# A change to a kernel

A Trainium2 kernel in raw Bass. Each change is traced through the code before it is run; then its result is given, and at the end why.

## The inputs

The reference program's inputs, by name, type and shape:

~~~text
x: float32 [32, 128, 512]
ctx_512: float32 [32, 128, 128]
g_xattn: float32 [1]
g_ffn: float32 [1]
L0_ffn_Wg1: float32 [8, 512]
L0_ffn_Wg2: float32 [8, 8]
L0_ffn_Wup: float32 [8, 256, 512]
L0_ffn_bup: float32 [8, 256]
L0_ffn_Wdown: float32 [8, 512, 256]
L0_ffn_bdown: float32 [8, 512]
~~~

## The kernel

This version passes the check below. Parts that the changes do not touch are left out, as marked.

~~~python
import concourse.bass as bass
from concourse import mybir
from contextlib import ExitStack
F32 = mybir.dt.float32
F32R = mybir.dt.float32r
BF16 = mybir.dt.bfloat16
I32 = mybir.dt.int32
U32 = mybir.dt.uint32
ALU = mybir.AluOpType
ACT = mybir.ActivationFunctionType
X_AXIS = mybir.AxisListType.X
P = 128
B, S, D = 32, 128, 512
KV, G, HD = 8, 4, 16
H = KV * G
E, HE = 8, 256
DC, HC = D // P, HE // P
# ... lines 18 to 24 stand in the diff
GROUPS = STAGES * E
KNOWN = 5
SURE = (KNOWN + 1) * E
PAIR = 2 * E
PAD = 64
REGION = B * S + P
ROWS = E * REGION
TILES = 2 * B + E - 1
EARLY = 2 * SEG[0] - (E - 1)
MIDDLE = 2 * SEG[KNOWN - 1]
PARTS = ((0, MIDDLE), (MIDDLE, TILES))
# ... lines 36 to 44 left out
O_LOAD, O_NORM, O_S, O_ST, O_OUT, O_GATE, O_ROUTE, O_SLOT = range(8)
# ... lines 46 to 50 left out
RING = 4
LOADS = 4
def valid(b, n=B):
    return not isinstance(b, int) or 0 <= b < n
def wait(eng, sem, value):
    if not isinstance(value, int) or value > 0:
        eng.wait_ge(sem, value)
# ... lines 58 to 62 left out
def level_of(m):
    return next(n for n in SEG if m < n)
# ... lines 65 to 75 left out
def block_kernel(nc, x_d, ctx_d, gx_d, gf_d, wg1_d, wg2_d, w_d, bup_d, bdn_d, out_d):
# ... lines 77 to 80 left out
    with top:
        def sb(name, shape, dt, stack=top):
            return stack.enter_context(nc.sbuf_tensor(name, shape, dt))
        def sem(name):
            return top.enter_context(nc.semaphore(name))
        slot_all = sb("slot_all", [P, 2 * B], F32)
        gap_all = sb("gap_all", [P, B], F32)
        filled = sb("filled", [P, (B + 1) * E], F32)
# ... lines 89 to 91 left out
        ident_f = sb("ident_f", [P, P], F32)
        tile_no = sb("tile_no", [P, 1], F32)
        e_no = sb("e_no", [P, E], F32)
# ... lines 95 to 116 left out
        v_aug = [sb(f"v_aug{i}", [P, KV * 32], F32, p1) for i in range(RING)]
        probs = sb("probs", [P, KV * G * S], F32, p1)
        o_sb = sb("o_sb", [P, G * S], F32, p1)
        nm_parts = sb("nm_parts", [P, D], BF16, p1)
# ... lines 121 to 123 left out
        tooth = sb("tooth", [P, PAIRS], F32, p1)
        parity = sb("parity", [P, 2], F32, p1)
        pick = [sb(f"pick{i}", [P, P], BF16, p1) for i in range(2)]
        ident_b = sb("ident_b", [P, P], BF16, p1)
        before = sb("before", [P, P], BF16, p1)
        ones_b = sb("ones_b", [P, P], BF16, p1)
# ... lines 130 to 157 left out
        cap = sb("cap", [P, GROUPS], F32, p1)
# ... lines 159 to 176 left out
        from_slot = sb("from_slot", [P, LEVELS * PAIR], F32, pt)
        back = sb("back", [P, LEVELS * PAIR], F32, pt)
        back_by = sb("back_by", [P, LEVELS * PAIR], F32, pt)
        shift = sb("shift", [P, 2 * B], F32, pt)
        newest = [sb(f"newest{i}", [P, PAD + GROUPS], F32, pt) for i in range(2)]
        cells = sb("cells", [P, (LEVELS - 1) * 2 * GAP * PAIR], F32, pt)
        pt.close()
        r_in += [sb(f"r_in{i}", [P, D], F32, p2) for i in range(1, RRING)]
        y1 = [sb(f"y1_{i}", [P, D], F32, p2) for i in range(YRING)]
        y2 = [sb(f"y2_{i}", [P, D], F32, p2) for i in range(YRING)]
        p2.close()
        p12.close()
        s_ps = top.enter_context(nc.psum_tensor("s_ps", [P, 2 * HALF], F32))
        st_ps = top.enter_context(nc.psum_tensor("st_ps", [P, 2 * HALF], F32))
        bank_q, bank_a, bank_b, bank_c = (top.enter_context(nc.psum_tensor(f"bank_{n}", [P, 512], F32)) for n in "qabc")
        bank = [s_ps[:, 0:512], s_ps[:, 512:1024], st_ps[:, 0:512], st_ps[:, 512:1024],
# ... lines 193 to 199 stand in the diff
        w_loaded = sem("w_loaded")
        w_hi_done, w_lo_done = sem("w_hi_done"), sem("w_lo_done")
        n_stats, n_mv, n_ve, n_rs, n_done = (sem(f"n_{n}") for n in ("stats", "mv", "ve", "rs", "done"))
        v_done, parity_done, pick_done = sem("v_done"), sem("parity_done"), sem("pick_done")
        qt_done, kt_done, qt_copied, kt_copied = sem("qt_done"), sem("kt_done"), sem("qt_copied"), sem("kt_copied")
        s_done, max_done = sem("s_done"), sem("max_done")
        nm_hi, nm_lo, nmt_done, nmt_copied = sem("nm_hi"), sem("nm_lo"), sem("nmt_done"), sem("nmt_copied")
        st_done = [sem(f"st_done{i}") for i in range(2)]
        exp_done = [sem(f"exp_done{i}") for i in range(2)]
        pv_done, o_copied, on_done = sem("pv_done"), sem("o_copied"), sem("on_done")
        rden_done, att_done, res_done = (sem(n) for n in ("rden_done", "att_done", "res_done"))
        res_stored = [sem(f"res_stored{i}") for i in range(2)]
        o_stats, o_mv, o_ve, o_rs, z_done = (sem(n) for n in ("o_stats", "o_mv", "o_ve", "o_rs", "z_done"))
        zt_done, zt_copied, lg1_done, th_done, lg2_done, lg_copied = (
            sem(n) for n in ("zt_done", "zt_copied", "lg1_done", "th_done", "lg2_done", "lg_copied"))
        top_done, idx_done, idxf_done, masks_done, m12_done, gap_done = (
            sem(n) for n in ("top_done", "idx_done", "idxf_done", "masks_done", "m12_done", "gap_done"))
        rank_done, pos_done, run_done, slot_done, sloti_done, slotall_done = (
            sem(n) for n in ("rank_done", "pos_done", "run_done", "slot_done", "sloti_done", "slotall_done"))
        scattered = [sem(f"scattered{i}") for i in range(RING)]
        bup_loaded, bdn_loaded, late_half, late_done = (
            sem(n) for n in ("bup_loaded", "bdn_loaded", "late_half", "late_done"))
        tab_step, zero_done, ends_done, pads_done, exp2_done, coef_step, rows_done = (
            sem(n) for n in ("tab_step", "zero_done", "ends_done", "pads_done", "exp2_done", "coef_step", "rows_done"))
        tab_in = [sem(f"tab_in{i}") for i in range(2)]
        tile_loaded = [sem(f"tile_loaded{i}") for i in range(RING)]
        ft_done, zh_done, zl_done, up_done, u_done, tanh_done, h_done = (
            sem(n) for n in ("ft_done", "zh_done", "zl_done", "up_done", "u_done", "tanh_done", "h_done"))
        ht_done, hh_done, hl_done, dn_done, y_done = (sem(n) for n in ("ht_done", "hh_done", "hl_done", "dn_done", "y_done"))
        y_stored = [sem(f"y_stored{i}") for i in range(2)]
        held = [sem(f"held{i}") for i in range(1)]
        y1_loaded = [sem(f"y1_loaded{i}") for i in range(YRING)]
        y2_loaded = [sem(f"y2_loaded{i}") for i in range(YRING)]
        r_loaded = [sem(f"r_loaded{i}") for i in range(RRING)]
        mix1, scaled, mix2 = sem("mix1"), sem("scaled"), sem("mix2")
        stored = [sem(f"stored{i}") for i in range(RRING)]
# ... lines 236 to 246 left out
        def _(sp):
            def first_tiles():
                for b in range(SEG[0] - RING, SEG[0]):
# ... lines 250 to 254 left out
            def step(s, u):
                if s == SOLO:
                    sp.wait_ge(pv_done, 2 * B)
                    sp.wait_ge(on_done, 2 * B)
                    sp.dma_start(bdn[:, :], bdn_d.to_broadcast([P, E * D])).then_inc(bdn_loaded, 16)
# ... lines 260 to 266 left out
                b, p = s - O_OUT, (u - O_OUT) % 2
# ... lines 268 to 279 left out
                if s == SOLO - 2:
# ... lines 281 to 285 left out
                    sp.dma_start(bup[:, :], bup_d.to_broadcast([P, E * HE])).then_inc(bup_loaded, 16)
# ... lines 287 to 303 left out
            for s in range(TSTEPS):
# ... lines 305 to 313 left out
                if valid(t, TILES):
                    sp.wait_ge(y_done, t + 1)
                    sp.dma_start(y_d[t * P:(t + 1) * P, :], y_sb[p][:, :]).then_inc(y_stored[p], 16)
                if s == 6:
                    scattered_all(sp)
                    sp.wait_ge(pads_done, 16 * E)
                    load_tile(EARLY)
                if 6 <= s < 6 + RING - 1:
# ... lines 322 to 328 stand in the diff
                            sp.wait_ge(res_stored[b % 2], ring2(b, b % 2))
                    load_residual(s - 20)
                for m in mixed_at(s - 3):
                    store_mixed(m)
                for m in mixed_at(s - 6):
                    if m + RRING < B:
                        load_residual(m + RRING)
            for q in range(RRING):
                sp.wait_ge(stored[q], 16 * len(range(q, B, RRING)))
        @block.gpsimd
        def _(pool):
            g = nc.gpsimd
            def hold(i, n):
# ... lines 342 to 379 stand in the diff
                ins.then_inc(tab_step, 1)
            def then(ins):
                step_of(ins)
                pool.wait_ge(tab_step, link[0])
            def tiles_up(caps, counts):
                then(g.tensor_scalar(caps, counts, 1.0 / P, 0.5 - 0.5 / P, ALU.mult, ALU.add))
                then(g.tensor_scalar(caps, caps, UP, None, ALU.add))
                then(g.tensor_scalar(caps, caps, -UP, None, ALU.add))
            def count_tiles(lo, hi):
                if lo == 0:
                    then(g.tensor_tensor(cap[:, 0:E], filled[:, SEG[0] * E:(SEG[0] + 1) * E], filled[:, 0:E],
                                         ALU.subtract))
# ... lines 392 to 400 stand in the diff
                        by_stage(cap, at, hi),
                        filled[:, first:first + (hi - at) * GAP * E].rearrange("p (j n) -> p j n", j=hi - at)[:, :, 0:E],
                        bases(hi - at), ALU.subtract))
            def add_up(t, n, down):
                while n > down:
                    n //= 2
                    then(g.tensor_tensor(t[..., 0:n], t[..., 0:n], t[..., n:2 * n], ALU.add))
            def sum_step(i, far, n):
                then(g.tensor_tensor(scan[1 - i][:, PAD:PAD + n], scan[i][:, PAD:PAD + n],
                                     scan[i][:, PAD - far:PAD + n - far], ALU.add))
            def highest_yet(a, b, pad, n, far):
                while far < n:
                    here, there = a[:, pad:pad + n], b[:, pad:pad + n]
                    then(g.tensor_tensor(there, a[:, pad - far:pad + n - far], here, ALU.subtract))
                    then(g.tensor_scalar(there, there, 0.0, None, ALU.max))
                    then(g.tensor_tensor(there, there, here, ALU.add))
                    a, b, far = b, a, 2 * far
                return a[:, pad:pad + n]
            def table(i, n):
                size = (SURE, GROUPS)[i]
                full = 1 << (size - 2).bit_length()
                lo, hi = PARTS[i]
                stages = size // E
                tend = scan[1][:, PAD:PAD + size]
                if n == 0:
                    count_tiles(*((0, KNOWN + 1), (KNOWN + 1, STAGES))[i])
                if n == 1:
                    at = cap[:, (0, SURE)[i]:size]
                    then(g.tensor_scalar(at, at, 1.0 / P, 0.5 - 0.5 / P, ALU.mult, ALU.add))
                    then(g.tensor_scalar(at, at, UP, None, ALU.add))
                    then(g.tensor_scalar(at, at, -UP, None, ALU.add))
                if n == 2:
# ... lines 433 to 435 left out
                    step_of(g.tensor_copy(scan[0][:, PAD:PAD + E], cap[:, 0:E]))
                    then(g.tensor_tensor(scan[0][:, PAD + E:PAD + size], cap[:, E:size], cap[:, 0:size - E],
                                         ALU.subtract))
# ... lines 439 to 444 left out
                if n == 5:
                    then(g.tensor_tensor(row0[:, 0:size], cap[:, 0:size], tend, ALU.subtract))
                    then(g.tensor_scalar(row0[:, 0:size], row0[:, 0:size], float(P), None, ALU.mult))
                    then(g.tensor_tensor(by_stage(row0, 0, stages), by_stage(row0, 0, stages), bases(stages), ALU.add))
                if n == 6:
                    then(g.tensor_tensor(drop[:, 0:size - 1], row0[:, 1:size], row0[:, 0:size - 1], ALU.subtract))
                    then(g.memset(over[:, size - 1:full], 0.0))
                    then(g.tensor_scalar(over[:, 0:size - 1], tend[:, 0:size - 1], tile_no[:, 0:1], None, ALU.is_le))
                if n == 7:
                    then(g.tensor_tensor(over[:, 0:size - 1], over[:, 0:size - 1], drop[:, 0:size - 1], ALU.mult))
                    add_up(over, full, 8)
                if n == 8:
                    add_up(over, 8, 1)
                    then(g.tensor_scalar(tile_row[:, :], tile_no[:, :], float(P), row0[:, 0:1], ALU.mult, ALU.add))
                    then(g.tensor_tensor(tile_row[:, :], tile_row[:, :], over[:, 0:1], ALU.add))
                    if i == 1:
                        then(g.tensor_scalar(tile_sum[:, :], tile_no[:, :], tend[:, GROUPS - 1:GROUPS], None,
                                             ALU.is_lt))
                        then(g.tensor_tensor(tile_row[:, :], tile_row[:, :], tile_sum[:, :], ALU.mult))
                if n == 9:
                    then(g.tensor_copy(col_r[:, :], tile_row[:, :]))
                    g.dma_start(tab_r[0:1, lo:hi], col_r[lo:hi, :]).then_inc(tab_in[i], 16)
                    then(g.tensor_scalar(over[:, 0:E], filled[:, 0:E], tile_row[:, 0:1], None, ALU.is_le))
                if n == 10:
                    add_up(over, E, 1)
                    then(g.tensor_scalar(over[:, 0:1], over[:, 0:1], -1.0, None, ALU.add))
                    then(g.tensor_copy(col_e[:, :], over[:, 0:1]))
                    g.dma_start(tab_e[0:1, lo:hi], col_e[lo:hi, :]).then_inc(tab_in[i], 16)
            def by_stage(t, lo=0, hi=STAGES):
                return t[:, lo * E:hi * E].rearrange("p (j e) -> p j e", e=E)
            def bases(n):
                return filled[:, 0:E].unsqueeze(1).to_broadcast([P, n, E])
            def newest_tiles():
# ... lines 478 to 481 left out
                step_of(g.tensor_copy(first[:, 0:E], cap[:, 0:E]))
                then(g.tensor_tensor(first[:, E:GROUPS], cap[:, E:GROUPS], cap[:, 0:GROUPS - E], ALU.subtract))
                then(g.tensor_scalar(first, first, 0.0, None, ALU.is_gt))
                then(g.tensor_tensor(first, first, tend, ALU.mult))
                then(g.tensor_tensor(low[:, :], cap[:, :], highest_yet(newest[0], newest[1], PAD, GROUPS, E),
                                     ALU.subtract))
                then(g.tensor_scalar(low[:, :], low[:, :], float(P), None, ALU.mult))
                then(g.tensor_tensor(by_stage(low), by_stage(low), bases(STAGES), ALU.add))
            def pairs_of(t):
                return t[:, :].rearrange("p (j e c) -> p j e c", e=E, c=2)
            def ways_back():
                step_of(g.tensor_copy(pairs_of(from_slot)[:, :, :, 0], bases(LEVELS)))
                then(g.tensor_scalar(pairs_of(from_slot)[:, :, :, 1], by_stage(cap, 0, LEVELS), float(P), None, ALU.mult))
                step_of(g.tensor_copy(pairs_of(back)[:, :, :, 0], by_stage(low, 0, LEVELS)))
                step_of(g.tensor_copy(pairs_of(back)[:, :, :, 1], by_stage(row0, 1)))
                then(g.tensor_tensor(pairs_of(from_slot)[:, :, :, 1], pairs_of(from_slot)[:, :, :, 1], bases(LEVELS),
                                     ALU.add))
                then(g.tensor_tensor(back_by[:, 1:LEVELS * PAIR], back[:, 1:LEVELS * PAIR],
                                     back[:, 0:LEVELS * PAIR - 1], ALU.subtract))
                then(g.tensor_copy(back_by[:, :].rearrange("p (j c) -> p j c", c=PAIR)[:, :, 0],
                                   back[:, :].rearrange("p (j c) -> p j c", c=PAIR)[:, :, 0]))
            def rows_of(lo, hi):
                first, last = (SEG[lo - 1] if lo else 0), SEG[hi - 1]
                nj, each = hi - lo, 2 * (last - first) // (hi - lo)
                cols = slice(2 * first, 2 * last)
                c = cells[:, 0:nj * each * PAIR].rearrange("p (j n c) -> p j n c", j=nj, c=PAIR)
                def per_level(t):
                    return (t[:, lo * PAIR:hi * PAIR].rearrange("p (j c) -> p j c", c=PAIR).unsqueeze(2)
                            .to_broadcast([P, nj, each, PAIR]))
                then(g.tensor_tensor(
                    c, slot_all[:, cols].rearrange("p (j n) -> p j n", j=nj).unsqueeze(3).to_broadcast(
                        [P, nj, each, PAIR]), per_level(from_slot), ALU.subtract))
                then(g.tensor_scalar(c, c, 0.0, None, ALU.is_ge))
                then(g.tensor_tensor(c, c, per_level(back_by), ALU.mult))
                add_up(c, PAIR, 1)
                then(g.tensor_tensor(shift[:, cols].rearrange("p (j n) -> p j n", j=nj),
                                     slot_all[:, cols].rearrange("p (j n) -> p j n", j=nj), c[:, :, :, 0],
                                     ALU.subtract))
                g.tensor_copy(rows_all[:, cols], shift[:, cols]).then_inc(rows_done, 1)
            def step(s, u):
                b0 = s - O_LOAD
                b1 = s - O_NORM
                b5, p5_, q5 = s - O_GATE, (u - O_GATE) % 2, (u - O_GATE) % RING
                b7, q7 = s - O_SLOT, (u - O_SLOT) % RING
                if valid(b1):
                    pool.wait_ge(w_hi_done, b1 + 1)
                    g.tensor_tensor(w_lo[:, bass.ds(b1 * WCHUNK, WCHUNK)], wst[:, :],
                                    w_hi[:, bass.ds(b1 * WCHUNK, WCHUNK)].bitcast(F32),
                                    ALU.subtract).then_inc(w_lo_done, 1)
                if valid(b5):
                    pool.wait_ge(res_loaded[p5_], ring2(b5, p5_))
                    pool.wait_ge(att_done, 2 * b5 + 2)
                    g.tensor_tensor(x_res[p5_][:, :], x_res[p5_][:, :], z[q5][:, :], ALU.add).then_inc(res_done, 1)
                    if TAB0 <= s < TAB0 + 11:
                        if s == TAB0:
                            pool.wait_ge(run_done, SEG[KNOWN - 1])
                        table(0, s - TAB0)
                    pool.wait_ge(o_mv, b5 + 1)
                    g.tensor_tensor(ve_o[:, :], mv_o[:, 1:2], eps[:, :], ALU.add).then_inc(o_ve, 1)
# ... lines 541 to 544 left out
                    hold(0, b7)
                    for j in range(2):
                        g.indirect_dma_start(
                            out=slots_d, out_offset=bass.IndirectOffsetOnAxis(ap=slot_i[q7][:, j:j + 1], axis=0),
                            in_=z[q7][:, :], in_offset=None).then_inc(scattered[q7], 16)
                if valid(b0):
                    pool.wait_ge(n_mv, b0 + 1)
                    wait(pool, n_done, b0)
# ... lines 553 to 558 stand in the diff
                    g.memset(r_in[0][:, :], 0.0).then_inc(zero_done, 1)
            pipeline(step, STEPS, RING)
            pool.wait_ge(run_done, B)
            for n in range(11):
                table(1, n)
            pool.wait_ge(slotall_done, B)
            scattered_all(pool)
            for b in range(B - 2, B):
                pool.wait_ge(res_stored[b % 2], ring2(b, b % 2))
# ... lines 568 to 574 stand in the diff
            def gather(m, n):
                for j, (y, done, read) in enumerate(((y2, y2_loaded, mix1), (y1, y1_loaded, mix2))):
                    if m - YRING < LATE:
                        wait(pool, read, m - YRING + 1)
                    else:
                        pool.wait_ge(late_done, m - YRING - LATE + 1)
                    g.indirect_dma_start(out=y[m % YRING][:, :], out_offset=None,
                                         in_=y_d[0:tiles_through(n) * P, :],
                                         in_offset=bass.IndirectOffsetOnAxis(
                                             ap=rows_all[:, 2 * m + 1 - j:2 * m + 2 - j], axis=0)
                                         ).then_inc(done[m % YRING], 16)
            for s in range(TSTEPS):
                for m in mixed_at(s - 2):
                    if m >= LATE:
                        continue
                    pool.wait_ge(r_loaded[m % RRING], 16 * (m // RRING + 1))
                    pool.wait_ge(mix1, m + 1)
                    g.tensor_tensor(r_in[m % RRING][:, :], r_in[m % RRING][:, :], y1[m % YRING][:, :],
# ... lines 593 to 599 stand in the diff
        @block.scalar
        def _(act):
            a = nc.scalar
            act.dma_start(gates_raw[:, 0:1], gx_d.rearrange("(a n) -> a n", a=1).to_broadcast([P, 1])).then_inc(const_dma, 16)
            act.dma_start(gates_raw[:, 1:2], gf_d.rearrange("(a n) -> a n", a=1).to_broadcast([P, 1])).then_inc(const_dma, 16)
# ... lines 605 to 613 stand in the diff
                a.activation(th_sb[:, :], bank_c[0:E, 0:S], ACT.Tanh).then_inc(th_done, 1)
            def gate_rows(b):
                act.wait_ge(zt_done, b + 1)
                wait(act, lg1_done, b)
                a.activation(z_t[:, :], bank_c[:, :], ACT.Copy).then_inc(zt_copied, 1)
            def step(s, u):
                b1, p1_, r1 = s - O_NORM, (u - O_NORM) % 2, (u - O_NORM) % RING
                b3, p3_ = s - O_ST, (u - O_ST) % 2
                b4 = s - O_OUT
                b5 = s - O_GATE
                b6 = s - O_ROUTE
                def exps(b, half, i):
# ... lines 626 to 629 left out
                    a.activation(out, st_ps[:, :].rearrange("t (k n) -> t k n", k=2), ACT.Exp,
                                 scale=HD ** -0.5).then_inc(exp_done[half], 1)
# ... lines 632 to 646 left out
                if valid(b1):
                    act.wait_ge(c_loaded[p1_], ring2(b1, p1_))
                    wait(act, pv_done, 2 * (b1 - 3))
                    a.activation(v_aug[r1][:, :].rearrange("p (k c) -> p k c", c=32)[:, :, 0:HD],
                                 c_in[p1_][:, :].rearrange("p (k d) -> p k d", d=HD), ACT.Copy,
                                 scale=gates[:, 0:1]).then_inc(v_done, 1)
                if valid(b3):
                    exps(b3, 0, 0)
# ... lines 655 to 660 stand in the diff
                    act.wait_ge(qt_done, b1 + 1)
                    a.activation(q_t[r1][:, :], bank_q[:, :], ACT.Copy).then_inc(qt_copied, 1)
                if valid(b4):
                    o_out(b4, 1)
                if valid(b3):
                    exps(b3, 0, 1)
                if valid(b5):
                    gate_rows(b5)
# ... lines 669 to 724 left out
            hidden(0)
            tile_tanh(1)
            gate_tanh(B - 1)
            for s in range(4, TSTEPS):
                tile_step(s)
                if s == 6:
                    act.wait_ge(gap_done, B)
                    a.activation(egap[:, :], gap_all[:, :], ACT.Exp).then_inc(exp2_done, 1)
# ... lines 733 to 746 stand in the diff
                v.reciprocal(rden[:, :].rearrange("p (g k) -> p g k", g=G), o[:, :, :, HD]).then_inc(rden_done, 1)
            def attend(b, q, grp):
                o = bank_b[:, :].rearrange("p (g k c) -> p g k c", g=G, c=32)
                dve.wait_ge(rden_done, 2 * b + grp + 1)
                if grp == 0:
                    wait(dve, scattered[q], ring4(b - RING, q, 32))
                v.tensor_tensor(
                    z[q][:, :].rearrange("p (k g d) -> p g k d", g=G, d=HD)[:, :, 4 * grp:4 * grp + 4, :],
                    o[:, :, :, 0:HD],
                    rden[:, :].rearrange("p (g k) -> p g k", g=G).unsqueeze(3).to_broadcast([P, G, 4, HD]),
                    ALU.mult).then_inc(att_done, 1)
            link = [0]
            def then(ins):
                link[0] += 1
                ins.then_inc(coef_step, 1)
                dve.wait_ge(coef_step, link[0])
            def weights_of_choices(n):
                if n == 0:
                    dve.wait_ge(exp2_done, 1)
                    then(v.tensor_scalar(coef[0][:, :], egap[:, :], 1.0, None, ALU.add))
                if n == 1:
                    then(v.reciprocal(coef[0][:, :], coef[0][:, :]))
                if n == 2:
                    dve.wait_ge(gate_ready, 1)
                    then(v.tensor_scalar(coef[0][:, :], coef[0][:, :], gates[:, 1:2], None, ALU.mult))
                if n == 3:
                    v.tensor_tensor(coef[1][:, :], coef[0][:, :], egap[:, :], ALU.mult).then_inc(coef_step, 1)
            def both_masks(b, p):
                dve.wait_ge(masks_done, 2 * b + 2)
                v.tensor_tensor(m12[p][:, :], m1[p][:, :], m2[p][:, :], ALU.add).then_inc(m12_done, 1)
            def place(b):
                dve.wait_ge(rank_done, b + 1)
                wait(dve, run_done, b)
                v.tensor_tensor(pos[:, :], bank_b[:, 0:E], filled[:, bass.ds(b * E, E)], ALU.add).then_inc(pos_done, 1)
                v.tensor_tensor(filled[:, bass.ds(b * E + E, E)], filled[:, bass.ds(b * E, E)],
                                bank_b[:, E:2 * E], ALU.add).then_inc(run_done, 1)
            def slots(b, p):
                dve.wait_ge(pos_done, b + 1)
                v.tensor_tensor_reduce(out=junk[:, 0:E], in0=m1[p][:, :], in1=pos[:, :], scale=1.0,
                                       scalar=0.0, op0=ALU.mult, op1=ALU.add,
                                       accum_out=slot_f[:, 0:1]).then_inc(slot_done, 1)
                v.tensor_tensor_reduce(out=junk[:, E:2 * E], in0=m2[p][:, :], in1=pos[:, :], scale=1.0,
                                       scalar=0.0, op0=ALU.mult, op1=ALU.add,
# ... lines 790 to 799 left out
            def choices(b, p):
                dve.wait_ge(top_done, b + 1)
                v.tensor_tensor(gap_all[:, bass.ds(b, 1)], top8[:, 1:2], top8[:, 0:1],
                                ALU.subtract).then_inc(gap_done, 1)
# ... lines 804 to 807 left out
            def masks(b, p):
                dve.wait_ge(idxf_done, b + 1)
                v.tensor_scalar(m1[p][:, :], e_no[:, :], idxf[:, 0:1], None,
                                ALU.is_equal).then_inc(masks_done, 1)
                v.tensor_scalar(m2[p][:, :], e_no[:, :], idxf[:, 1:2], None,
                                ALU.is_equal).then_inc(masks_done, 1)
            def step(s, u):
                b0, p0_ = s - O_LOAD, (u - O_LOAD) % 2
                b1, p1_ = s - O_NORM, (u - O_NORM) % 2
                b2, p2_ = s - O_S, (u - O_S) % 2
                b3, p3_ = s - O_ST, (u - O_ST) % 2
                b4, q4 = s - O_OUT, (u - O_OUT) % RING
# ... lines 820 to 822 left out
                def maxima(j):
# ... lines 824 to 827 left out
                    v.tensor_reduce(out, s_ps[:, :].rearrange("s (r g c t) -> s r g c t", r=2, g=2, c=2),
                                    X_AXIS, ALU.max, negate=True).then_inc(max_done, 1)
                if valid(b3):
                    hi, lo = (nm_parts[:, :].rearrange("s (n c) -> s n c", c=HD)[:, :, j:j + 1] for j in range(2))
# ... lines 832 to 834 left out
                    v.tensor_copy(hi, src).then_inc(nm_hi, 1)
                    dve.wait_ge(nm_hi, b3 + 1)
                    v.tensor_tensor(lo, src, hi, ALU.subtract).then_inc(nm_lo, 1)
# ... lines 838 to 847 left out
                if valid(b1):
                    dve.wait_ge(n_rs, b1 + 1)
                    wait(dve, qt_done, b1)
                    v.tensor_scalar(q_perm[:, :].rearrange("s (g k d) -> s k g d", g=G, d=HD),
                                    x_in[p1_][:, :].rearrange("s (k g d) -> s k g d", g=G, d=HD),
                                    mv_n[:, 0:1], rs_n[:, :], ALU.subtract, ALU.mult).then_inc(n_done, 1)
# ... lines 854 to 870 left out
                if valid(b5):
                    dve.wait_ge(o_rs, b5 + 1)
                    v.tensor_scalar(z[q5][:, :], x_res[p5_][:, :], mv_o[:, 0:1], rs_o[:, :], ALU.subtract,
                                    ALU.mult).then_inc(z_done, 1)
# ... lines 875 to 884 left out
                if valid(b2):
                    maxima(3)
                if valid(b0):
                    dve.wait_ge(x_loaded[p0_], ring2(b0, p0_))
                    v.bn_stats(st_n[:, :], x_in[p0_][:, :]).then_inc(n_stats, 1)
                if valid(b0):
                    dve.wait_ge(n_stats, b0 + 1)
                if valid(b6):
# ... lines 893 to 898 stand in the diff
            expert = {}
            def experts(t):
                if valid(t, TILES) and t not in expert:
                    dve.wait_ge(tab_in[0 if t < MIDDLE else 1], 32)
                    last = min(t + LOADS, MIDDLE if t < MIDDLE else TILES)
                    _, found = nc.values_load_multi_w_load_instructions(
                        tab_e[0:1, t:last], engines=[mybir.EngineType.DVE], min_val=0, max_val=E - 1,
                        skip_runtime_bounds_check_because="an entry counts the true ones of E comparisons, less one")
                    expert.update(zip(range(t, last), found))
            def hidden_rest(t):
# ... lines 909 to 911 left out
                v.tensor_tensor(hl[p][:, :], bank[4 + p][:, 0:HE], hh[p][:, :].bitcast(F32),
                                ALU.subtract).then_inc(hl_done, 1)
            def rows_rest(t):
# ... lines 915 to 917 left out
                v.tensor_tensor(zl[p][:, :], bank[p][:, :], zh[p][:, :].bitcast(F32),
                                ALU.subtract).then_inc(zl_done, 1)
            def biased(t):
# ... lines 921 to 925 left out
                v.tensor_tensor(u_sb[p][:, :], bank[2 + p][:, 0:HE], bup[:, bass.ds(expert[t] * HE, HE)],
                                ALU.add).then_inc(u_done, 1)
            def out_rows(t):
# ... lines 929 to 933 left out
                v.scalar_tensor_tensor(y_sb[p][:, :], bank[4 + p][:, :], 0.5, bdn[:, bass.ds(expert[t] * D, D)],
                                       ALU.mult, ALU.add).then_inc(y_done, 1)
            def gated(t):
# ... lines 937 to 939 left out
                v.scalar_tensor_tensor(t_sb[p][:, :], t_sb[p][:, :], 1.0, u_sb[p][:, :], ALU.add,
                                       ALU.mult).then_inc(h_done, 1)
            def mixed_late(m):
# ... lines 943 to 945 left out
                v.scalar_tensor_tensor(r_in[r][:, :], y2[y][:, :], coef[1][:, m:m + 1], r_in[r][:, :],
                                       ALU.mult, ALU.add).then_inc(late_half, 1)
                dve.wait_ge(late_half, i + 1)
                dve.wait_ge(y1_loaded[y], 16 * (m // YRING + 1))
                v.scalar_tensor_tensor(r_in[r][:, :], y1[y][:, :], coef[0][:, m:m + 1], r_in[r][:, :],
                                       ALU.mult, ALU.add).then_inc(late_done, 1)
            def tile_step(s):
# ... lines 953 to 965 left out
                for m in mixed_at(s - 1):
# ... lines 967 to 971 left out
                    v.scalar_tensor_tensor(y1[m % YRING][:, :], y1[m % YRING][:, :], coef[0][:, m:m + 1],
                                           y2[m % YRING][:, :], ALU.mult, ALU.add).then_inc(mix1, 1)
# ... lines 974 to 990 left out
            v.tensor_scalar(z[b % RING][:, :], x_res[p][:, :], mv_o[:, 0:1], rs_o[:, :], ALU.subtract,
                            ALU.mult).then_inc(z_done, 1)
# ... lines 993 to 1021 left out
            v.tensor_copy(ends[:, :], filled[:, B * E:(B + 1) * E]).then_inc(ends_done, 1)
            for s in range(5, TSTEPS):
                tile_step(s)
        @block.tensor
        def _(pe):
            t_ = nc.tensor
            def turn_over(n):
                for _ in range(n):
# ... lines 1030 to 1037 stand in the diff
                pe.wait_ge(zt_copied, b + 1)
                for c in range(DC):
                    last = t_.matmul(bank_c[0:E, 0:S], wg1[:, c * E:(c + 1) * E], z_t[:, P * c:P * c + P],
                                     start=(c == 0), stop=(c == DC - 1))
                last.then_inc(lg1_done, 1)
            def gate_second(b):
                pe.wait_ge(th_done, b + 1)
                t_.matmul(bank_c[:, 0:E], th_sb[:, :], wg2[:, :], start=True, stop=True).then_inc(lg2_done, 1)
            def rank(b, p):
                pe.wait_ge(m12_done, b + 1)
                t_.matmul(bank_b[:, 0:E], before[:, :], m12[p][:, :], start=True, stop=True)
                t_.matmul(bank_b[:, E:2 * E], ones_b[:, :], m12[p][:, :], start=True,
                          stop=True).then_inc(rank_done, 1)
            def gate_rows(q):
                for c in range(DC):
                    last = t_.transpose(bank_c[:, P * c:P * c + P], z[q][:, P * c:P * c + P], ident_f[:, :])
                last.then_inc(zt_done, 1)
            def step(s, u):
                b1, p1_ = s - O_NORM, (u - O_NORM) % 2
                b2, r2 = s - O_S, (u - O_S) % RING
                b3, p3_, r3 = s - O_ST, (u - O_ST) % 2, (u - O_ST) % RING
                b4, p4_, r4 = s - O_OUT, (u - O_OUT) % 2, (u - O_OUT) % RING
# ... lines 1060 to 1063 left out
                def weighted_sum(b, r, grp):
# ... lines 1065 to 1067 left out
                    for j in range(4):
                        k = 4 * grp + j
                        last = t_.matmul(bank_a[32 * j:32 * j + 32, :], v_aug[r][:, 32 * k:32 * k + 32],
                                         probs[:, k * G * S:(k + 1) * G * S], start=True, stop=True,
                                         tile_position=(0, 32 * j))
                    last.then_inc(pv_done, 1)
                def rows_back(b, grp):
                    pe.wait_ge(o_copied, 2 * b + grp + 1)
                    for g_ in range(G):
                        last = t_.transpose(bank_b[:, P * g_:P * g_ + P], o_sb[:, S * g_:S * g_ + S], ident_f[:, :])
                    last.then_inc(on_done, 1)
                def scores(j):
# ... lines 1080 to 1082 left out
                    def part(gg):
                        for rr in range(2):
                            row, g_ = ROWS32 * (2 * half + rr), 2 * i + gg
                            last = t_.matmul(s_ps[:, HALF * rr + 2 * P * gg:HALF * rr + 2 * P * (gg + 1)],
# ... lines 1087 to 1089 left out
                        return last
# ... lines 1091 to 1109 left out
                                      q_t[r][row:row + ROWS32, :], start=True, stop=False, tile_position=(row, 0))
                    if valid(b2):
                        part(1).then_inc(s_done, 1)
                    if valid(b):
                        for rr in range(2):
                            row = ROWS32 * (2 * over + rr)
                            last = t_.matmul(st_ps[:, HALF * rr:HALF * (rr + 1)], pick[i][row:row + ROWS32, :],
# ... lines 1117 to 1124 stand in the diff
                if valid(b3):
                    pe.wait_ge(nm_lo, b3 + 1)
                    pe.wait_ge(qt_copied, b2 + 1 if valid(b2) else B)
                    for g_ in range(G):
                        last = t_.transpose(bank_q[:, :].bitcast(BF16)[:, P * g_:P * g_ + P],
# ... lines 1130 to 1136 stand in the diff
                    rank(b7, p7_)
                if valid(b6):
                    gate_second(b6)
                if valid(b4):
                    weighted_sum(b4, r4, 0)
                scores(2)
                if valid(b4):
                    if valid(b7):
# ... lines 1145 to 1149 left out
                if valid(b1):
# ... lines 1151 to 1155 left out
                    t_.transpose(bank_c[:, 0:P], c_in[p1_][:, :], ident_f[:, :]).then_inc(kt_done, 1)
                    if s < O_OUT:
# ... lines 1158 to 1163 left out
                    for g_ in range(G):
                        last = t_.transpose(bank_q[:, P * g_:P * g_ + P], q_perm[:, P * g_:P * g_ + P], ident_f[:, :])
                    last.then_inc(qt_done, 1)
                    if s < O_OUT:
                        turn_over(SPIN_NEXT)
                scores(3)
                if O_S <= s < O_OUT:
# ... lines 1171 to 1183 left out
            def tile_rows(t):
                p, r = t % 2, t % RING
                pe.wait_ge(tile_loaded[r], ring4(t, r, 16))
                for c in range(DC):
                    last = t_.transpose(bank[p][:, P * c:P * c + P], z_s[r][:, P * c:P * c + P], ident_f[:, :])
                last.then_inc(ft_done, 1)
            def hidden(t):
# ... lines 1191 to 1193 left out
                for c in range(HC):
                    last = t_.transpose(bank[4 + p][:, P * c:P * c + P], t_sb[p][:, P * c:P * c + P], ident_f[:, :])
                last.then_inc(ht_done, 1)
            def up(t):
# ... lines 1198 to 1200 left out
                for c in range(DC):
# ... lines 1202 to 1204 left out
                    last = t_.matmul(o, zl[p][:, P * c:P * c + P], w_hi[:, cols], start=False, stop=(c == DC - 1))
                last.then_inc(up_done, 1)
            def down(t):
# ... lines 1208 to 1210 left out
                for c in range(HC):
# ... lines 1212 to 1214 left out
                    last = t_.matmul(o, hl[p][:, P * c:P * c + P], w_hi[:, cols], start=False, stop=(c == HC - 1))
                last.then_inc(dn_done, 1)
# ... lines 1217 to 1290 left out
~~~

## The check

Each version is built for the chip and then run in the instruction-level simulator with its race detector on. The run must end, and the outputs must be finite and agree with the reference within bounds. A version can fail by a data race, a semaphore race, a deadlock, NaN or inf, wrong values, a read of memory that it has not written, or a refusal by the build. The simulator fills memory that was never written with NaN and refuses most reads of bytes that still belong to an earlier tile.

## Change 1, to the kernel above

~~~diff
--- before.py
+++ after.py
@@ -18,7 +18,7 @@
 PAIRS = KV // 2
 ROWS32 = 2 * HD
 HALF = G * P
-SEG = tuple(range(8, B + 1, 2))
+SEG = tuple(range(8, B, 2)) + (B - 1, B)
 GAP = SEG[1] - SEG[0]
 LEVELS = len(SEG)
 STAGES = LEVELS + 1
@@ -193,7 +193,7 @@
                 bank_q[:, :], bank_a[:, :], bank_b[:, :], bank_c[:, :]]
         const_ready = sem("const_ready")
         const_dma = sem("const_dma")
-        gate_ready, spin_ready = sem("gate_ready"), sem("spin_ready")
+        gate_ready, spin_ready, const_more = sem("gate_ready"), sem("spin_ready"), sem("const_more")
         x_loaded = [sem(f"x_loaded{i}") for i in range(2)]
         c_loaded = [sem(f"c_loaded{i}") for i in range(2)]
         res_loaded = [sem(f"res_loaded{i}") for i in range(2)]
@@ -322,7 +322,7 @@
                     load_tile(EARLY + s - 5)
                 if 20 <= s < 20 + RRING:
                     if s == 20:
-                        sp.wait_ge(rows_done, 2)
+                        sp.wait_ge(rows_done, 3)
                         scattered_all(sp)
                         sp.wait_ge(pads_done, 16 * E)
                         for b in range(B - 2, B):
@@ -342,38 +342,39 @@
                 wait(pool, held[i], n)
                 g.tensor_tensor(tock[:, i:i + 1], tick[:, :], tick[:, :], ALU.mult).then_inc(held[i], 1)
             g.memset(spin[:, :], 0.0).then_inc(spin_ready, 1)
-            g.memset(ident_f[:, :], 0.0).then_inc(const_ready, 1)
-            g.memset(ident_b[:, :], 0.0).then_inc(const_ready, 1)
-            g.memset(before[:, :], 0.0).then_inc(const_ready, 1)
-            g.memset(ones_b[:, :], 1.0).then_inc(const_ready, 1)
             g.memset(minus_half[:, :], -0.5).then_inc(const_ready, 1)
             g.memset(eps[:, :], EPS).then_inc(const_ready, 1)
             g.memset(tick[:, :], 1.0).then_inc(const_ready, 1)
+            g.memset(ident_f[:, :], 0.0).then_inc(const_ready, 1)
+            g.memset(tooth[:, :], 1.0).then_inc(const_ready, 1)
             for i in range(RING):
                 g.memset(v_aug[i][:, :], 0.0).then_inc(const_ready, 1)
-            g.memset(nm_parts[:, :], 0.0).then_inc(const_ready, 1)
-            g.memset(tooth[:, :], 1.0).then_inc(const_ready, 1)
-            g.iota(filled[:, 0:E], [[REGION, E]], base=0, channel_multiplier=0,
-                   allow_small_or_imprecise_dtypes=True).then_inc(const_ready, 1)
-            g.iota(tile_no[:, :], [[0, 1]], base=0, channel_multiplier=1,
-                   allow_small_or_imprecise_dtypes=True).then_inc(const_ready, 1)
-            g.iota(e_no[:, :], [[1, E]], base=0, channel_multiplier=0,
-                   allow_small_or_imprecise_dtypes=True).then_inc(const_ready, 1)
-            pool.wait_ge(const_ready, 16)
-            for m in (ident_f, ident_b):
-                g.affine_select(out=m[:, :], in_=m[:, :], compare_op=ALU.not_equal, fill=1.0, base=0,
-                                pattern=[[-1, P]], channel_multiplier=1).then_inc(const_ready, 1)
-            g.affine_select(out=before[:, :], in_=before[:, :], compare_op=ALU.is_ge, fill=1.0, base=0,
+            pool.wait_ge(const_ready, 9)
+            g.affine_select(out=ident_f[:, :], in_=ident_f[:, :], compare_op=ALU.not_equal, fill=1.0, base=0,
                             pattern=[[-1, P]], channel_multiplier=1).then_inc(const_ready, 1)
             g.affine_select(out=tooth[:, :], in_=tooth[:, :], compare_op=ALU.is_ge, fill=0.0, base=-HD,
                             pattern=[[-ROWS32, PAIRS]], channel_multiplier=1).then_inc(parity_done, 1)
             pool.wait_ge(parity_done, 1)
             g.affine_select(out=tooth[:, :], in_=tooth[:, :], compare_op=ALU.is_ge, fill=0.0, base=ROWS32 - 1,
                             pattern=[[ROWS32, PAIRS]], channel_multiplier=-1).then_inc(parity_done, 1)
-            last = g.memset(v_aug[0][:, :].rearrange("p (k c) -> p k c", c=32)[:, :, HD:HD + 1], 1.0)
-            for i in range(1, RING):
-                last = g.memset(v_aug[i][:, :].rearrange("p (k c) -> p k c", c=32)[:, :, HD:HD + 1], 1.0)
-            last.then_inc(const_ready, 1)
+            for i in range(RING):
+                g.memset(v_aug[i][:, :].rearrange("p (k c) -> p k c", c=32)[:, :, HD:HD + 1], 1.0
+                         ).then_inc(const_ready, 1)
+            def more_constants():
+                for t in (ident_b, before, nm_parts):
+                    g.memset(t[:, :], 0.0).then_inc(const_more, 1)
+                g.memset(ones_b[:, :], 1.0).then_inc(const_more, 1)
+                g.iota(filled[:, 0:E], [[REGION, E]], base=0, channel_multiplier=0,
+                       allow_small_or_imprecise_dtypes=True).then_inc(const_more, 1)
+                g.iota(tile_no[:, :], [[0, 1]], base=0, channel_multiplier=1,
+                       allow_small_or_imprecise_dtypes=True).then_inc(const_more, 1)
+                g.iota(e_no[:, :], [[1, E]], base=0, channel_multiplier=0,
+                       allow_small_or_imprecise_dtypes=True).then_inc(const_more, 1)
+                pool.wait_ge(const_more, 7)
+                g.affine_select(out=ident_b[:, :], in_=ident_b[:, :], compare_op=ALU.not_equal, fill=1.0, base=0,
+                                pattern=[[-1, P]], channel_multiplier=1).then_inc(const_more, 1)
+                g.affine_select(out=before[:, :], in_=before[:, :], compare_op=ALU.is_ge, fill=1.0, base=0,
+                                pattern=[[-1, P]], channel_multiplier=1).then_inc(const_more, 1)
             link = [0]
             def step_of(ins):
                 link[0] += 1
@@ -392,9 +393,9 @@
                     then(g.tensor_scalar(cap[:, 0:E], cap[:, 0:E], float(1 - P), None, ALU.add))
                 at = max(lo, 1)
                 first = SEG[at - 1] * E
-                if hi == STAGES:
-                    then(g.tensor_tensor(cap[:, (hi - 1) * E:hi * E], filled[:, B * E:(B + 1) * E], filled[:, 0:E],
-                                         ALU.subtract))
+                while SEG[hi - 2] > B - 2:
+                    then(g.tensor_tensor(cap[:, (hi - 1) * E:hi * E], filled[:, SEG[hi - 2] * E:(SEG[hi - 2] + 1) * E],
+                                         filled[:, 0:E], ALU.subtract))
                     hi -= 1
                 if hi > at:
                     then(g.tensor_tensor(
@@ -553,6 +554,8 @@
                     g.tensor_tensor(ve_n[:, :], mv_n[:, 1:2], eps[:, :], ALU.add).then_inc(n_ve, 1)
                     pool.wait_ge(n_ve, b0 + 1)
                     g.tensor_tensor(rs_n[:, :], ve_n[:, :], minus_half[:, :], ALU.pow).then_inc(n_rs, 1)
+                if s == 0:
+                    more_constants()
                 if s == SOLO:
                     pool.wait_ge(st_done[1], 2 * B)
                     pool.wait_ge(on_done, 2 * B)
@@ -568,7 +571,8 @@
             newest_tiles()
             ways_back()
             rows_of(0, 1)
-            rows_of(1, LEVELS)
+            rows_of(1, LEVELS - 2)
+            rows_of(LEVELS - 2, LEVELS)
             def stored_through(n):
                 for p in range(2):
                     pool.wait_ge(y_stored[p], ring2(n - 1 - (n - 1 - p) % 2, p))
@@ -593,7 +597,7 @@
                                     ALU.add).then_inc(mix2, 1)
                 for m in mixed_at(s + 4):
                     if m == 0:
-                        pool.wait_ge(rows_done, 2)
+                        pool.wait_ge(rows_done, 3)
                     if m == 0 or m in SEG:
                         stored_through(tiles_through(level_of(m)))
                     gather(m, level_of(m))
@@ -605,9 +609,9 @@
             act.dma_start(wg1[:, :], wg1_d).then_inc(const_dma, 16)
             act.dma_start(wg2[:, :], wg2_d).then_inc(const_dma, 16)
             act.wait_ge(const_dma, 64)
-            act.wait_ge(const_ready, 20)
             a.activation(gates[:, :], gates_raw[:, :], ACT.Tanh).then_inc(gate_ready, 1)
             act.wait_ge(gate_ready, 1)
+            act.wait_ge(const_ready, 14)
             def gate_tanh(b):
                 act.wait_ge(lg1_done, b + 1)
                 wait(act, lg2_done, b)
@@ -655,6 +659,8 @@
                 if valid(b1):
                     act.wait_ge(kt_done, b1 + 1)
                     wait(act, st_done[1], 2 * (b1 - 4) + 2)
+                    if s == O_NORM:
+                        act.wait_ge(pick_done, 2)
                     for i in range(2):
                         a.activation(k_t[r1][:, i * P:(i + 1) * P], bank_c[:, 0:P], ACT.Copy,
                                      scale=parity[:, i:i + 1]).then_inc(kt_copied, 1)
@@ -733,14 +739,14 @@
         @block.vector
         def _(dve):
             v = nc.vector
-            dve.wait_ge(const_ready, 20)
-            dve.wait_ge(parity_done, 2)
-            v.tensor_reduce(parity[:, 1:2], tooth[:, :], X_AXIS, ALU.add).then_inc(parity_done, 1)
-            dve.wait_ge(parity_done, 3)
-            v.tensor_scalar(parity[:, 0:1], parity[:, 1:2], -1.0, 1.0, ALU.mult, ALU.add).then_inc(parity_done, 1)
-            dve.wait_ge(parity_done, 4)
-            for i in range(2):
-                v.tensor_copy(pick[i][:, :], parity[:, i:i + 1].to_broadcast([P, P])).then_inc(pick_done, 1)
+            def parities():
+                dve.wait_ge(parity_done, 2)
+                v.tensor_reduce(parity[:, 1:2], tooth[:, :], X_AXIS, ALU.add).then_inc(parity_done, 1)
+                dve.wait_ge(parity_done, 3)
+                v.tensor_scalar(parity[:, 0:1], parity[:, 1:2], -1.0, 1.0, ALU.mult, ALU.add).then_inc(parity_done, 1)
+                dve.wait_ge(parity_done, 4)
+                for i in range(2):
+                    v.tensor_copy(pick[i][:, :], parity[:, i:i + 1].to_broadcast([P, P])).then_inc(pick_done, 1)
             def weights_sum(b, grp):
                 o = bank_b[:, :].rearrange("p (g k c) -> p g k c", g=G, c=32)
                 dve.wait_ge(on_done, 2 * b + grp + 1)
@@ -893,6 +899,9 @@
                     choices_out(b6)
                 if valid(b0):
                     v.bn_aggr(mv_n[:, :], st_n[:, :]).then_inc(n_mv, 1)
+                if s == 0:
+                    parities()
+                    dve.wait_ge(const_more, 9)
                 if valid(b6):
                     masks(b6, p6_)
             pipeline(step, SOLO, RING)
@@ -1030,8 +1039,7 @@
                     t_.matmul(bank_a[:, :], spin[:, 0:P], spin[:, :], start=True, stop=True)
             pe.wait_ge(spin_ready, 1)
             turn_over(SPIN_FIRST)
-            pe.wait_ge(const_ready, 20)
-            pe.wait_ge(pick_done, 2)
+            pe.wait_ge(const_ready, 14)
             def gate_first(b):
                 if b == 0:
                     pe.wait_ge(const_dma, 64)
@@ -1117,8 +1125,11 @@
                                              nm_t[p][row:row + ROWS32, :], start=False, stop=True,
                                              tile_position=(row, 0))
                         last.then_inc(st_done[over], 1)
+                if s == O_S:
+                    pe.wait_ge(const_more, 9)
+                    pe.wait_ge(pick_done, 2)
                 scores(0)
-                if s < O_OUT:
+                if O_S <= s < O_OUT:
                     turn_over(SPIN_NEXT)
                 if valid(b6):
                     gate_first(b6)
@@ -1130,7 +1141,7 @@
                                             nm_parts[:, P * g_:P * g_ + P], ident_b[:, :])
                     last.then_inc(nmt_done, 1)
                 scores(1)
-                if s < O_OUT:
+                if O_S <= s < O_OUT:
                     turn_over(SPIN_NEXT)
                 if valid(b7):
                     pe.wait_ge(att_done, 2 * b5 + 2 if valid(b5) else 2 * B)
~~~

### Trace

**1. Hunks in order.**
- `SEG`: now `range(8, 32, 2) + (31, 32)`. This feeds `LEVELS`, `STAGES`, `GROUPS`, `EARLY`, `MIDDLE`, the widths of `cap`, `from_slot`, `back`, `back_by`, `newest` and `cells`, and `level_of`.
- New semaphore `const_more`.
- SP waits `rows_done` 3.
- Pool preamble: order and counts of `const_ready`; `ident_b`, `before`, `nm_parts`, `ones_b`, `filled`, `tile_no`, `e_no` move to `more_constants`.
- `count_tiles`: an `if` becomes a `while`.
- Pool step 0 calls `more_constants`.
- `rows_of` is called three times; the Pool gather waits for 3.
- ACT: `const_ready` 14, after the gate tanh; a `pick_done` wait at `O_NORM`.
- DVE: the preamble becomes `parities()`, called at step 0, then a wait `const_more` 9.
- PE: `const_ready` 14; at `O_S` waits on `const_more` and `pick_done`; two spins narrowed to `O_S <= s`.

**2. Derived sizes.** `range(8, 32, 2)` gives 8 to 30, 12 entries, so `LEVELS` = 14 (was 13), `STAGES` = 15, `GROUPS` = 120 (was 112). `GAP` = 2, `SEG[0]` = 8, `SEG[4]` = 16, hence `EARLY` = 9, `MIDDLE` = 32 and `SURE` = 48 are unchanged.

**3. Does `count_tiles` read the right columns?** For part 0, hi = 6: `SEG[4]` = 16 is not above 30, so the loop does not run; the batch form covers at = 1 to 6, as before. For part 1, hi = 15: `SEG[13]` = 32 > 30 writes `cap[:, 112:120]` from `filled[:, 256:264]`. At hi = 14, `SEG[12]` = 31 > 30 writes `cap[:, 104:112]` from `filled[:, 248:256]`. At hi = 13, `SEG[11]` = 30 stops it. Then at = 6, `first` = 18·8 = 144, and the slice runs 144 to 144 + 7·16 = 256 of 264 columns. Its seven entries are 18, 20, ..., 30, stages 6 to 12. All columns 48 to 119 are written once, after `pool.wait_ge(run_done, B)`.

**4. Do the scans still fit?** `full` = 1 << (118).bit_length() = 128, the same as for 110. The memset covers 119 to 127, the compare 0 to 118. `highest_yet` uses far 8, 16, 32, 64; 64 < 120 as 64 < 112, so the step count and final buffer stay the same, and `PAD` = 64 holds the furthest reach. The prefix-sum driver lies in omitted lines 433 to 444; doubling to 64 covers 120 as it covered 112, so `scan[1]` as the end buffer keeps the same parity if it doubles from 1.

**5. Are all columns of `rows_all` produced?**
- `rows_of(0, 1)`: columns 0 to 15, nj 1, each 16, 256 cells.
- `rows_of(1, 12)`: first 8, last 30, nj 11, each 44 // 11 = 4, columns 16 to 59, 704 cells.
- `rows_of(12, 14)`: first 30, last 32, nj 2, each 2, columns 60 to 63, 64 cells.

`cells` has 13·4·16 = 832 columns. Batch 30 gets level 12 and batch 31 level 13. The former single call over uneven gaps is gone. Each call increments `rows_done` once, giving 3, and both printed waits ask for 3. The trailing copy of one call reads `shift`, while the next call first writes `cells` and then other columns of `shift`; no bytes collide.

**6. Can `r_in` or `y1` overwrite the temporary region early?** They reuse addresses closed by `pt.close()`. SP waits `rows_done` 3 before the printed residual start, and Pool waits 3 before gather 0. The third increment follows the last read of `shift`, so the reuse is ordered.

**7. Do the gathers ask for enough tiles?** `level_of(30)` = 31 and `level_of(31)` = 32. The condition `m in SEG` is true at 31, so `stored_through` is repeated there. Rounding up eight expert counts through batch 30 needs at most 2·31 + 7 = 69 tiles. `tiles_through`, `mixed_at` and `LATE` are in omitted lines, so their exact values are not settled here. For an odd n such as 69, `n - 1 - (n - 1 - p) % 2` gives 68 for p = 0 and 67 for p = 1, the right last tiles.

**8. `const_ready` count.** `minus_half`, `eps`, `tick`, `ident_f`, `tooth` make 5, plus four `v_aug`: 9, which Pool waits for. Then `ident_f`'s select gives 10 and four ones memsets give 14. Each has its own increment now; the Trainium skill's "GPSIMD Engine Reference" says consecutive Pool instructions are no barrier between cores, and counting every one is a sound form. PE and ACT wait for the full 14, which no subset of increments can meet.

**9. `const_more` count.** Three zero memsets, `ones_b` and three iotas make 7; Pool waits 7, and two selects give 9. `ident_b` and `before` are selected only after 7. Pool's own readers of `filled` and `tile_no` come after that wait.

**10. Who reads moved constants, and after what?** DVE reads `filled` and `e_no` and writes `nm_parts` only from later steps; `dve.wait_ge(const_more, 9)` at s = 0 precedes them. In step 0 before it, DVE does only `bn_stats` and `bn_aggr`, which need none. PE uses `ident_b`, `before`, `ones_b` from step 3 on, behind its waits at s = 2. In step 1 PE transposes with `ident_f`, covered by 14. Pool's `eps` and `minus_half` are covered by the wait for 9.

**11. Is `parity` ready for ACT?** Formerly PE's preamble wait for `pick_done` covered ACT through `kt_done`. Now `act.wait_ge(pick_done, 2)` stands before the first `scale=parity[:, i:i + 1]`. The pick copies follow `parity_done` 4, so the value 2 implies both parity columns. ACT's early tanh reads `gates_raw`, guarded by `const_dma` 64. `v_aug` is written by ACT after 14.

**12. Can step 0 cycle?** DVE posts `n_mv` before `parities()` and before waiting on `const_more`. Pool in step 0 waits `n_mv` 1, and `wait(pool, n_done, 0)` emits nothing; it then issues `more_constants`. `parity_done` 2 comes from Pool's preamble. ACT in step 1 needs `pick_done` from DVE's step 0, and PE in step 2 needs both. Every edge points backwards. `parity_done` gets DVE's increments only after DVE saw 2, so Pool's wait for 1 is unambiguous.

**13. PE spins.** `turn_over` writes `bank_a` from `spin`; removing calls at s = 0 and 1 removes no increment or wait. No reader depends on them.

**14. Static tests on `s`.** `s == 0`, `s == O_NORM`, `s == O_S` match the style of `s == SOLO` and `O_S <= s < O_OUT` already printed; O_OUT = 4 needs steps 0 to 3 as plain integers, so the new tests fall in that range.

**15. Space.** The printed tensors of `pt` grow by 3·64 + 2·32 + 256 = 512 bytes; `cap` by 32. The growth is small, and the total cannot be formed from the printed lines.

**16. Weighing.** No printed line yields a fault. The riskiest new access is ACT's read of `parity` in step 1, closed by `act.wait_ge(pick_done, 2)`; next is the split of the last two levels, closed by `rows_of(LEVELS - 2, LEVELS)` and `rows_done` 3. What remains is the omitted scheduling of `mixed_at` and `LATE` with a one-batch last level, and overlaps of p1 with later tensors. The forecast is that the version passes.

Verdict before the run: it passes the check (chance of passing: 80 in 100).

### Result

The version passed the check. It also gave the right result on a Trainium2 chip.

## Why change 1 passed

A near version failed with a data race:

~~~text
RaceCondition: Single-core race (core 0)
READ(parity) without proper synchronization with prior op WRITE(parity) which is DVE instruction #4, but this READ is only synchronized with DVE instructions through #0.
Prior Instruction I-5038 : DVE TensorScalarPtr wait:S[parity_done]>=3 out=[dt.float32@parity_set:[[2, 128], [1, 1]]] in=[dt.float32@parity_set+1:[[2, 128], [1, 1]], -1, 1] op0=AluOpType.mult reverse0=False op1=AluOpType.add reverse1=False apply_transpose=False is_tensor_scalar_addr=False is_scalar_tensor_tensor=False is_tensor_tensor_scan=False negate_second_output=False  update:S[parity_done]++1
[cut]
~~~

From that version to this one:

~~~diff
--- before.py
+++ after.py
@@ -660,4 +660,6 @@
                     act.wait_ge(kt_done, b1 + 1)
                     wait(act, st_done[1], 2 * (b1 - 4) + 2)
+                    if s == O_NORM:
+                        act.wait_ge(pick_done, 2)
                     for i in range(2):
                         a.activation(k_t[r1][:, i * P:(i + 1) * P], bank_c[:, 0:P], ACT.Copy,
~~~

The change moves the `parity` computation from DVE's preamble into `parities()` at step 0. It also moves PE's `pe.wait_ge(pick_done, 2)` from its preamble to `s == O_S`, step 2. ACT reads `scale=parity[:, i:i + 1]` already at `O_NORM`, step 1.

Before the change, `act.wait_ge(kt_done, b1 + 1)` carried the order: PE posted `kt_done` only after its preamble wait on `pick_done`, which DVE raises after both parity columns. Now PE's first transpose into `bank_c` waits for `const_ready` 14, to which DVE adds nothing, so `kt_done` no longer implies `parity`. `wait(act, st_done[1], 2 * (b1 - 4) + 2)` emits nothing at b1 = 0.

`act.wait_ge(pick_done, 2)` restores the edge: the pick copies follow `dve.wait_ge(parity_done, 4)`. It stands in step 1 only, and ACT's later reads follow it in its queue.

The near version lacks just these two lines. Its message names DVE's write of `parity` (I-5038, waiting `parity_done` 3), DVE instruction #4, while the reader is ordered only through #0. The reader is cut; likely it is ACT's first `k_t` activation. The rule comes from the message: a read on another engine needs a chain of waits from the write. On a chip the near version was not run.

The trace in hindsight. The forecast was right. Step 11 decided it: it names the lost route through `kt_done` and the line that replaces it.

Step 10 is false in "DVE does only `bn_stats` and `bn_aggr`": `parities()` also runs before the `const_more` wait, with a reduce, a `tensor_scalar` and two copies. They read `tooth` and `parity`, so none needs `const_more`.

Step 5 is false in "The former single call over uneven gaps": the old `SEG` ran 8 to 32 in equal gaps of 2, giving 48 // 12 = 4 columns each.

Steps 4, 7, 14 and 15 rested partly on left-out lines (scan driver, `mixed_at`, `LATE`, `pipeline`, the full space total). The pass settles those doubts for this version in the simulator, and the chip's output was right too.

To carry over. When a wait in one engine's preamble is moved to a later step, list the other engines that inherited order through that engine's semaphores, and check that each one's first read of the data still follows the producer.
